# A change to a kernel

A Trainium2 kernel in raw Bass. Each change is traced through the code before it is run; then its result is given, and at the end why.

## The inputs

The reference program's inputs, by name, type and shape:

~~~text
L0_attn_x: float32 [8, 256, 128]
L0_attn_Wqa: float32 [128, 64]
L0_attn_Wqb: float32 [64, 128]
L0_attn_Wkva: float32 [128, 32]
L0_attn_Wkvb: float32 [32, 64]
L0_attn_Wout: float32 [128, 128]
L0_attn_bout: float32 [128]
L0_ffn_wqkv: float32 [2, 128, 1536]
L0_ffn_q_scale: float32 [2, 64]
L0_ffn_k_scale: float32 [2, 64]
L0_ffn_wo: float32 [2, 512, 128]
L0_ffn_ln_g: float32 [2, 128]
L0_ffn_ln_b: float32 [2, 128]
L0_ffn_w1: float32 [2, 128, 682]
L0_ffn_b1: float32 [2, 682]
L0_ffn_w2: float32 [2, 341, 128]
L0_ffn_b2: float32 [2, 128]
~~~

## The kernel

This version passes the check below. Parts that the changes do not touch are left out, as marked.

~~~python
import numpy as np
import concourse.bass as bass
from concourse import mybir
from contextlib import ExitStack
FP32 = mybir.dt.float32
BF16 = mybir.dt.bfloat16
ALU = mybir.AluOpType
ACT = mybir.ActivationFunctionType
AX = mybir.AxisListType
PARTS = 128
BATCH, SEQ, DIM = 8, 256, 128
TILES = SEQ // PARTS
A_HEADS, A_KV = 16, 4
A_D = DIM // A_HEADS
A_GROUP = A_HEADS // A_KV
A_QL, A_KVL = 64, 32
A_QK = A_HEADS + A_KV
A_SCALE = A_D ** -0.5
SPLIT = 3
A_STACK = SPLIT * SPLIT * A_D
DEPTH, HEADS, HD = 2, 8, 64
WINDOW = 64
INNER = HEADS * HD
PAIRS = HEADS // 2
QK_SCALE = 8.0
HID = int(DIM * 4 * 2 / 3)
HCH = [(c, min(PARTS, HID - c)) for c in range(0, HID, PARTS)]
NCH = len(HCH)
GROUPS = BATCH // 2
GT = 2 * TILES
EPS = 1e-5
TINY = 1e-24
NEG = -1e30
C_ID = 0
C_MA = C_ID + PARTS
# ... lines 36 to 38 left out
C_RA = C_MB1 + B1K
C_RB = C_RA + 2 * TILES * A_D
C_END = C_RB + 2 * TILES * 2 * HD
def shape_constants():
# ... lines 43 to 65 left out
    for n, (lo, hi) in enumerate(((cos, cos), (-sin, sin))):
        tab = np.concatenate([lo, hi], 1)
        both = np.stack([tab * np.tile(scale, 2), tab / np.tile(scale, 2)], 1).astype(f)
# ... lines 69 to 71 left out
ONE = 1
class Own:
    def __init__(self, eng, sem, per):
        self.eng, self.sem, self.per, self.n, self.base = eng, sem, per, 0, 0
    def begin(self, index):
        self.base, self.n = index * self.per, 0
    def end(self):
        assert self.n == self.per, (self.sem.name, self.n, self.per)
    def step(self, ins):
        self.n += 1
        ins.then_inc(self.sem, 1)
        self.eng.wait_ge(self.sem, self.base + self.n)
def build_program(nc, a, out):
    ctx = ExitStack()
    with ctx:
        def sb(name, shape, dt=FP32):
            return ctx.enter_context(nc.sbuf_tensor(name, shape, dt))
        def pb(name, shape, dt=FP32):
            return ctx.enter_context(nc.psum_tensor(name, shape, dt))
        def sem(name):
            return ctx.enter_context(nc.semaphore(name))
# ... lines 93 to 111 left out
        A_W = DIM + 2 * A_KV * A_D
# ... lines 113 to 184 left out
        bank = [pb(f"bank{i}", [PARTS, 1024]) for i in range(4)]
# ... lines 186 to 189 left out
        def S(name):
            if name not in names:
                names[name] = sem(name)
            return names[name]
        block = ctx.enter_context(nc.Block())
        def plain(eng):
            eng.sem_inc(S("plain"), 1)
        def full(i):
            return bank[i // 2][:, (i % 2) * 512:(i % 2) * 512 + 512]
        sc_a = [bank[0], bank[1]]
        USES_A = [(0, 0, 8), (1, 0, 4), (1, 4, 4), (0, 8, 8), (1, 8, 4), (1, 12, 4)]
        NUA = len(USES_A)
# ... lines 202 to 204 left out
        def keys_a(qt):
            return (qt + 1) * PARTS
        def p_slice_a(qt, h):
            return p_a[:, h, 0:PARTS] if qt == 0 else p_a[:, h, PARTS:PARTS + SEQ]
        USES_B = [(0, (0, 2, 4, 6)), (0, (1, 3, 5, 7)), (1, (0, 2)), (1, (1, 3)), (1, (4, 6)), (1, (5, 7))]
        NUB = len(USES_B)
# ... lines 211 to 214 left out
        def keys_b(qt):
            return PARTS if qt == 0 else B1K
        def p_slice_b(par, qt, h):
            return p_b0[par][:, h, :] if qt == 0 else p_b1[par][:, h, WINDOW:SEQ]
        def done(x, per, first):
            return per * x if first else per * (x - 1)
        lnf = [full(0), full(1)]
        up = [[full(2), full(3)], [full(4), full(5)]]
# ... lines 223 to 261 left out
        FFN_LOADS = 1 + 3 * NCH + 3
        @block.tensor
        def _(t):
            for name in ("a_xnT a_qkv a_st a_sc a_pT a_pv a_oT a_y a_h0T b_qk b_vp b_trT b_sc b_pT b_pv b_y f_h f_ty f_up "
                         "f_down").split():
                t.sem_inc(S(name), ONE)
# ... lines 268 to 274 left out
            t.wait_ge(S("consts_cast"), 1)
            def a_norm_t(b, first=False):
                t.wait_ge(S("a_xn"), ONE + b + 1)
                if not first:
                    t.wait_ge(S("a_h0T_out"), ONE + b - 1)
                for n in range(TILES):
                    m = t.transpose(misc_a[:, n * PARTS:(n + 1) * PARTS], xn[:, n, :], ident)
                m.then_inc(S("a_xnT"), 1)
            def a_proj(b):
                t.wait_ge(S("a_xnT_out"), ONE + b + 1)
                for n in range(TILES):
                    m = t.matmul(misc_a[:, n * A_W:(n + 1) * A_W], xnT[:, n * PARTS:(n + 1) * PARTS], w_a[:, :],
                                 start=True, stop=True)
                m.then_inc(S("a_qkv"), 1)
# ... lines 289 to 356 left out
                if more:
                    t.wait_ge(S("a_rope"), ONE + b + 2)
                else:
                    t.wait_ge(S("a_h0T_out"), ONE + b)
                for n in range(TILES):
                    m = t.transpose(misc_a[:, n * PARTS:(n + 1) * PARTS], o_a[:, n, :], ident)
                m.then_inc(S("a_oT"), 1)
                t.wait_ge(S("a_oT_out"), ONE + b + 1)
                for n in range(TILES):
                    m = t.matmul(misc_a[:, n * DIM:(n + 1) * DIM], oT_a[:, n * PARTS:(n + 1) * PARTS], wout[:, :],
                                 start=True, stop=True)
                m.then_inc(S("a_y"), 1)
            def a_h0(b):
                t.wait_ge(S("a_h0"), ONE + b + 1)
                for n in range(TILES):
                    m = t.transpose(misc_a[:, n * PARTS:(n + 1) * PARTS], z_a[:, n, :], ident)
                m.then_inc(S("a_h0T"), 1)
            def a_body(b, more):
                a_scores(b, 0)
                a_scores(b, 1)
                if more:
                    a_norm_t(b + 1)
                a_scores(b, 2)
                a_scores(b, 3)
                if more:
                    a_proj(b + 1)
                for h in range(4):
                    a_turn_p(b, h)
                    if h >= 1:
                        a_values(b, h - 1)
                a_scores(b, 4)
                for h in range(4, 8):
                    a_turn_p(b, h)
                    a_values(b, h - 1)
                a_scores(b, 5)
                for h in range(8, A_HEADS):
                    a_turn_p(b, h)
                    a_values(b, h - 1)
                a_values(b, A_HEADS - 1)
                if more:
                    a_stack_t(b + 1)
                a_out(b, more)
                a_h0(b)
            t.wait_ge(S("w_ready"), 2)
            a_norm_t(0, first=True)
            a_proj(0)
            a_stack_t(0)
            with t.Fori(0, BATCH - 1) as b:
                a_body(b, True)
            a_body(BATCH - 1, False)
            def b_proj(i, n):
                if n == 0:
                    t.wait_ge(S("b_hT"), ONE + 2 * i + 2)
                    t.wait_ge(S("b_trT_out"), ONE + 4 * i)
                else:
                    t.wait_ge(S("b_rot"), ONE + 2 * i + 1)
                for c in range(2):
                    m = t.matmul(pj[:, c * INNER:(c + 1) * INNER], hT[:, n * PARTS:(n + 1) * PARTS],
                                 wqkv[:, c * INNER:(c + 1) * INNER], start=True, stop=True)
                m.then_inc(S("b_qk"), 1)
            def b_v(i):
                t.wait_ge(S("b_rot"), ONE + 2 * i + 2)
                for n in range(TILES):
                    m = t.matmul(pj[:, n * INNER:(n + 1) * INNER], hT[:, n * PARTS:(n + 1) * PARTS],
                                 wqkv[:, 2 * INNER:3 * INNER], start=True, stop=True)
                    m.then_inc(S("b_vp"), 1)
            def b_turn_qk(i, n):
                t.wait_ge(S("b_qkr"), ONE + 2 * i + n + 1)
                for c in range(2):
                    if n == 0:
                        t.wait_ge(S("b_v"), ONE + 2 * i + c + 1)
                    else:
                        t.wait_ge(S("b_trT_out"), ONE + 4 * i + c + 1)
                    for p in range(PAIRS):
                        m = t.transpose(pj[:, c * 512 + p * PARTS:c * 512 + (p + 1) * PARTS],
                                        rc[:, n, c, p * PARTS:(p + 1) * PARTS], ident)
                    m.then_inc(S("b_trT"), 1)
            def b_scores(x, par, u):
                qt, heads = USES_B[u]
                nk = keys_b(qt)
                if u == 0:
                    t.wait_ge(S("b_trT_out"), ONE + 4 * x + 4)
                t.wait_ge(S("b_exp"), ONE + x * NUB + (u - 2 if u >= 2 else 0))
                dst = sc_b[u % 3]
                mask = mask_b0[:, :, :] if qt == 0 else mask_b1[:, :, :]
                k0, k1 = (0, PARTS) if qt == 0 else (WINDOW, SEQ)
                t.matmul(dst[:, 0:len(heads) * nk], ident_h[:, :], mask.rearrange("p a b -> p (a b)"),
                         start=True, stop=False, skip_group_check=True)
                for n, h in enumerate(heads):
                    r = (h % 2) * HD
                    m = t.matmul(dst[:, n * nk:(n + 1) * nk],
                                 qkT[par][r:r + HD, 0, h // 2, qt * PARTS:(qt + 1) * PARTS],
                                 qkT[par][r:r + HD, 1, h // 2, k0:k1], start=False, stop=True,
                                 skip_group_check=True)
                m.then_inc(S("b_sc"), 1)
            def b_turn_p(i, par, h):
                t.wait_ge(S("b_p"), ONE + i * HEADS + h + 1)
                t.wait_ge(S("b_pT_act" if h % 2 == 0 else "b_pT_dve"), ONE + i * (HEADS // 2) + h // 2)
                dst = pt_b[h % 2]
                t.transpose(dst[:, 0:PARTS], p_b0[par][:, h, :], ident)
                for kb in range(2):
                    m = t.transpose(dst[:, (kb + 1) * PARTS:(kb + 2) * PARTS],
                                    p_b1[par][:, h, kb * PARTS:(kb + 1) * PARTS], ident)
                m.then_inc(S("b_pT"), 1)
            def b_values(i, par, p):
                t.wait_ge(S("b_pT_act"), ONE + i * (HEADS // 2) + p + 1)
                t.wait_ge(S("b_pT_dve"), ONE + i * (HEADS // 2) + p + 1)
                if p == 0:
                    t.wait_ge(S("b_x"), ONE + i)
                if p == 2:
                    t.wait_ge(S("b_o"), ONE + 2 * i + 1)
                for kb in range(2):
                    q0 = kb * PARTS
                    for k in range(2):
                        h = 2 * p + k
                        src = pT_b[:, h % 4, 0:SEQ] if kb == 0 else pT_b[:, h % 4, SEQ:SEQ + PARTS]
                        m = t.matmul(ov_b[k * HD:(k + 1) * HD, (p % 2) * SEQ + q0:(p % 2) * SEQ + SEQ],
                                     v_b[par][:, kb, h * HD:(h + 1) * HD], src, start=(kb == 0), stop=(kb == 1),
                                     skip_group_check=True)
                m.then_inc(S("b_pv"), 1)
            def b_out(i):
                t.wait_ge(S("b_o"), ONE + 2 * i + 2)
                for p in range(PAIRS):
                    m = t.matmul(ov_b[:, 0:SEQ], wo[:, p, :], oT_b[:, p, :], start=(p == 0), stop=(p == PAIRS - 1))
                m.then_inc(S("b_y"), 1)
            def b_step(i, par, one, two):
                nxt = 1 - par
                if one:
                    b_v(i + 1)
                b_turn_p(i, par, 0)
                b_turn_p(i, par, 1)
                if one:
                    b_turn_qk(i + 1, 0)
                b_values(i, par, 0)
                b_turn_p(i, par, 2)
                b_turn_p(i, par, 3)
                if one:
                    b_turn_qk(i + 1, 1)
                b_values(i, par, 1)
                if one:
                    b_scores(i + 1, nxt, 0)
                if two:
                    b_proj(i + 2, 0)
                if one:
                    b_scores(i + 1, nxt, 1)
                b_turn_p(i, par, 4)
                b_turn_p(i, par, 5)
                if one:
                    b_scores(i + 1, nxt, 2)
                b_values(i, par, 2)
                b_turn_p(i, par, 6)
                b_turn_p(i, par, 7)
                if one:
                    b_scores(i + 1, nxt, 3)
                b_values(i, par, 3)
                if two:
                    b_proj(i + 2, 1)
                if one:
                    b_scores(i + 1, nxt, 4)
                b_out(i)
                if one:
                    b_scores(i + 1, nxt, 5)
            def f_norm_t(i):
                t.wait_ge(S("f_hT"), ONE + 4 * i + 4)
                t.wait_ge(S("f_y"), ONE + i)
                for n in range(GT):
                    m = t.transpose(lnf[0][:, n * PARTS:(n + 1) * PARTS], hTf[:, n // TILES, (n % TILES) * PARTS:(n % TILES + 1) * PARTS], ident)
                m.then_inc(S("f_h"), 1)
            def f_back_t(i):
                t.wait_ge(S("f_y"), ONE + i + 1)
                t.wait_ge(S("f_yT"), ONE + i)
                for n in range(GT):
                    m = t.transpose(lnf[1][:, n * PARTS:(n + 1) * PARTS], yf[:, n, :], ident)
                m.then_inc(S("f_ty"), 1)
            def f_up(i, c):
                if c == 0:
                    t.wait_ge(S("f_yT"), ONE + i + 1)
                h0, n = HCH[c]
                use = i * NCH + c
                if c < 2:
                    t.wait_ge(S("f_act"), ONE + i * NCH)
                else:
                    t.wait_ge(S("f_act"), ONE + i * NCH + c - 1)
                for half in range(2):
                    col = (1 - half) * HID + h0
                    m = t.matmul(up[half][c % 2][0:n, :], w1[:, col:col + n], yfT[:, :], start=True, stop=True)
                    m.then_inc(S("f_up"), 1)
            def f_down(i, c):
                h0, n = HCH[c]
                t.wait_ge(S("f_act"), ONE + i * NCH + c + 1)
                if c == 0:
                    t.wait_ge(S("f_x"), ONE + i)
                m = t.matmul(down[:, :], w2[0:n, c, :], act[0:n, c, :], start=(c == 0), stop=(c == NCH - 1))
                if c == NCH - 1:
                    m.then_inc(S("f_down"), 1)
            def f_body(i, more):
                f_up(i, 0)
                f_up(i, 1)
                if more:
                    f_norm_t(i + 1)
                f_up(i, 2)
                f_down(i, 0)
                f_down(i, 1)
                f_down(i, 2)
                if more:
                    f_back_t(i + 1)
            with t.Fori(0, DEPTH) as l:
                i0 = l * BATCH
                t.wait_ge(ld_att, l * 64 + 64)
                t.wait_ge(S("a_h0T_out"), ONE + BATCH)
                t.wait_ge(S("f_x"), ONE + l * GROUPS)
                b_proj(i0, 0)
                b_proj(i0, 1)
                b_v(i0)
                b_turn_qk(i0, 0)
                b_turn_qk(i0, 1)
                b_proj(i0 + 1, 0)
                b_proj(i0 + 1, 1)
                for u in range(NUB):
                    b_scores(i0, 0, u)
                with t.Fori(0, (BATCH - 2) // 2) as j:
                    b_step(i0 + 2 * j, 0, True, True)
# ... lines 579 to 582 left out
                t.wait_ge(ld_ffn, (l + 1) * (16 * FFN_LOADS))
                t.wait_ge(S("b_x"), ONE + i0 + BATCH)
                f_norm_t(g0)
                f_back_t(g0)
# ... lines 587 to 596 left out
        def _(s):
            for name in ("a_xnT_out a_st_out a_exp a_pT_act a_oT_out a_h0T_out b_hT b_sq b_v b_trT_out b_exp b_pT_act b_o "
                         "f_hT f_yT f_gate").split():
                s.sem_inc(S(name), ONE)
# ... lines 601 to 607 left out
            def a_xnT(b):
                s.wait_ge(S("a_xnT"), ONE + b + 1)
                s.wait_ge(S("a_qkv"), ONE + b)
                s.activation(xnT[:, :], misc_a[:, 0:SEQ], ACT.Copy).then_inc(S("a_xnT_out"), 1)
            def a_stack_out(b):
                k = 0
                for n in range(TILES):
                    for h0 in range(0, A_QK, 8):
                        hs = min(8, A_QK - h0)
                        s.wait_ge(S("a_st"), ONE + b * 6 + k + 1)
                        if k == 0:
                            s.wait_ge(S("a_sc"), ONE + b * NUA)
                        src = pt_a[k % 2].bitcast(BF16)[0:A_STACK, 0:hs * PARTS].rearrange("p (h q) -> p h q", h=hs)
                        s.activation(qkT_a[:, h0:h0 + hs, n * PARTS:(n + 1) * PARTS], src, ACT.Copy)\
                            .then_inc(S("a_st_out"), 1)
                        k += 1
            def a_exp(b, u):
                qt, h0, nh = USES_A[u]
                s.wait_ge(S("a_sc"), ONE + b * NUA + u + 1)
                s.wait_ge(S("a_nm"), ONE + b * NUA + u + 1)
                if u == 0:
                    s.wait_ge(S("a_pT"), ONE + b * A_HEADS)
                nk = keys_a(qt)
                for i in range(nh):
                    m = s.activation(p_slice_a(qt, h0 + i), sc_a[u % 2][:, i * nk:(i + 1) * nk], ACT.Exp,
                                     bias=nm_a[:, qt, h0 + i:h0 + i + 1], scale=A_SCALE,
                                     accum_out=sum_a[:, qt, h0 + i:h0 + i + 1])
                m.then_inc(S("a_exp"), 1)
            def a_pT_out(b, h):
                s.wait_ge(S("a_pT"), ONE + b * A_HEADS + h + 1)
                if h >= 4:
                    s.wait_ge(S("a_pv"), ONE + b * A_HEADS + h - 3)
                s.activation(pT_a[:, h % 4, :], pt_a[h % 2][:, 0:PARTS + SEQ], ACT.Copy).then_inc(S("a_pT_act"), 1)
            def a_tail(b):
                s.wait_ge(S("a_oT"), ONE + b + 1)
                s.activation(oT_a[:, :], misc_a[:, 0:SEQ], ACT.Copy).then_inc(S("a_oT_out"), 1)
                s.wait_ge(S("a_h0T"), ONE + b + 1)
                s.activation(xT[:, bass.ds(b, 1), :].rearrange("p o s -> p (o s)"), misc_a[:, 0:SEQ], ACT.Copy)\
                    .then_inc(S("a_h0T_out"), 1)
# ... lines 647 to 660 left out
                    a_pT_out(b, h)
                if more:
                    a_stack_out(b + 1)
                a_tail(b)
            a_xnT(0)
            a_stack_out(0)
            with s.Fori(0, BATCH - 1) as b:
                a_body(b, True)
            a_body(BATCH - 1, False)
            def b_hT(i, b):
                s.wait_ge(S("b_vp"), ONE + 2 * i)
                src = xT[:, bass.ds(b, 1), :].rearrange("p o s -> p (o s)")
                s.activation(hT[0:64, :], src[0:64, :], ACT.Copy).then_inc(S("b_hT"), 1)
                s.activation(hT[64:128, 1:SEQ], src[64:128, 0:SEQ - 1], ACT.Copy).then_inc(S("b_hT"), 1)
            def b_sq(i, n):
                s.wait_ge(S("b_qk"), ONE + 2 * i + n + 1)
                s.wait_ge(S("b_ss"), ONE + 2 * i + n)
                s.activation(sq[:, :, :].rearrange("p c n -> p (c n)"), pj[:, :], ACT.Square).then_inc(S("b_sq"), 1)
            def b_v(x, par, first=False):
                for n in range(TILES):
                    s.wait_ge(S("b_vp"), ONE + 2 * x + n + 1)
                    if n == 0:
                        s.wait_ge(S("b_pv"), ONE + done(x, PAIRS, first))
                    s.activation(v_b[par][:, n, :], pj[:, n * INNER:(n + 1) * INNER], ACT.Copy).then_inc(S("b_v"), 1)
            def b_qkT(x, par, n, first=False):
                for c in range(2):
                    s.wait_ge(S("b_trT"), ONE + 4 * x + 2 * n + c + 1)
                    if n == 0 and c == 0:
                        s.wait_ge(S("b_sc"), ONE + done(x, NUB, first))
                    s.activation(qkT[par][:, c, :, n * PARTS:(n + 1) * PARTS],
                                 pj[:, c * 512:(c + 1) * 512].rearrange("p (a q) -> p a q", a=PAIRS),
                                 ACT.Copy).then_inc(S("b_trT_out"), 1)
            def b_exp(x, par, u, first=False):
                qt, heads = USES_B[u]
                s.wait_ge(S("b_sc"), ONE + x * NUB + u + 1)
                s.wait_ge(S("b_nm"), ONE + x * NUB + u + 1)
                if u == 0:
                    s.wait_ge(S("b_pT"), ONE + done(x, HEADS, first))
                nk = keys_b(qt)
                for n, h in enumerate(heads):
                    m = s.activation(p_slice_b(par, qt, h), sc_b[u % 3][:, n * nk:(n + 1) * nk], ACT.Exp,
                                     bias=nm_b[par][:, qt, h:h + 1], scale=r_q8[par][:, qt, h:h + 1],
                                     accum_out=sum_b[par][:, qt, h:h + 1])
                m.then_inc(S("b_exp"), 1)
            def b_pT_out(i, h):
                s.wait_ge(S("b_pT"), ONE + i * HEADS + h + 1)
                if h >= 4:
                    s.wait_ge(S("b_pv"), ONE + i * PAIRS + h // 2 - 1)
                s.activation(pT_b[:, h % 4, :], pt_b[h % 2][:, 0:PARTS + SEQ], ACT.Copy).then_inc(S("b_pT_act"), 1)
            def b_o(i, k):
                s.wait_ge(S("b_pv"), ONE + i * PAIRS + 2 * k + 2)
                s.wait_ge(S("b_y"), ONE + i)
                s.activation(oT_b[:, 2 * k:2 * k + 2, :], ov_b[:, :].rearrange("p (a q) -> p a q", a=2), ACT.Copy)\
                    .then_inc(S("b_o"), 1)
            def b_step(i, b, par, one, two):
                nxt = 1 - par
                if one:
                    b_v(i + 1, nxt)
                b_pT_out(i, 0)
                if one:
                    b_qkT(i + 1, nxt, 0)
                b_pT_out(i, 2)
                if one:
                    b_qkT(i + 1, nxt, 1)
                if two:
                    b_hT(i + 2, b + 2)
                if one:
                    b_exp(i + 1, nxt, 0)
                if two:
                    b_sq(i + 2, 0)
                b_pT_out(i, 4)
                b_o(i, 0)
                if one:
                    b_exp(i + 1, nxt, 1)
                b_pT_out(i, 6)
                if one:
                    b_exp(i + 1, nxt, 2)
                    b_exp(i + 1, nxt, 3)
                b_o(i, 1)
                if two:
                    b_sq(i + 2, 1)
                if one:
                    b_exp(i + 1, nxt, 4)
                    b_exp(i + 1, nxt, 5)
            def f_hT(i, g):
                s.wait_ge(S("f_h"), ONE + i)
                src = xT[:, bass.ds(g * 2, 2), :]
                for n in range(2):
                    s.activation(hTf[0:64, n, :], src[0:64, n, :], ACT.Copy).then_inc(S("f_hT"), 1)
                    s.activation(hTf[64:128, n, 1:SEQ], src[64:128, n, 0:SEQ - 1], ACT.Copy).then_inc(S("f_hT"), 1)
            def f_yT(i):
                s.wait_ge(S("f_ty"), ONE + i + 1)
                s.wait_ge(S("f_up"), ONE + i * (2 * NCH))
                s.activation(yfT[:, :], lnf[1], ACT.Identity, bias=ln_b[:, 0:1], scale=ln_g[:, 0:1])\
                    .then_inc(S("f_yT"), 1)
            def f_gate(i, c):
                h0, n = HCH[c]
                s.wait_ge(S("f_up"), ONE + i * (2 * NCH) + 2 * c + 1)
                s.wait_ge(S("f_act"), ONE + i * NCH)
                s.activation(gate[0:n, c, :], up[0][c % 2][0:n, :], ACT.Gelu, bias=b1[0:n, 1, c:c + 1])\
                    .then_inc(S("f_gate"), 1)
            def f_body(i, g, more):
                if more:
                    f_hT(i + 1, g + 1)
                for c in range(NCH):
                    f_gate(i, c)
                if more:
                    f_yT(i + 1)
            with s.Fori(0, DEPTH) as l:
                i0 = l * BATCH
                s.wait_ge(S("b_zero"), 2)
                s.wait_ge(S("f_x"), ONE + l * GROUPS)
                s.wait_ge(S("a_h0T_out"), ONE + BATCH)
                b_hT(i0, 0)
                b_sq(i0, 0)
                b_sq(i0, 1)
                b_v(i0, 0, first=True)
                b_qkT(i0, 0, 0, first=True)
                b_qkT(i0, 0, 1, first=True)
                b_hT(i0 + 1, 1)
                b_sq(i0 + 1, 0)
                b_sq(i0 + 1, 1)
                for u in range(NUB):
                    b_exp(i0, 0, u, first=True)
                with s.Fori(0, (BATCH - 2) // 2) as j:
                    b_step(i0 + 2 * j, 2 * j, 0, True, True)
                    b_step(i0 + 2 * j + 1, 2 * j + 1, 1, True, True)
                b_step(i0 + (BATCH - 2), BATCH - 2, 0, True, False)
                b_step(i0 + (BATCH - 1), BATCH - 1, 1, False, False)
                g0 = l * GROUPS
                s.wait_ge(ld_ffn, (l + 1) * (16 * FFN_LOADS))
                s.wait_ge(S("b_x"), ONE + i0 + BATCH)
                f_hT(g0, 0)
                f_yT(g0)
                with s.Fori(0, GROUPS - 1) as g:
# ... lines 796 to 798 left out
        def _(v):
            for name in ("a_ve a_xn a_rope a_nm a_pT_dve a_o a_ve2 a_h0 b_tab b_ss b_n2 b_rot b_r8 b_scq b_mx b_nm b_inv "
                         "b_p b_pT_dve b_x f_st f_mv f_ve f_y f_act f_x").split():
                v.sem_inc(S(name), ONE)
            v.memset(minus_half[:, :], -0.5).then_inc(S("half"), 1)
# ... lines 804 to 819 left out
            def bcast_heads(x, n, h, d):
                return x.unsqueeze(2).broadcast_to([PARTS, n, h, d])
# ... lines 822 to 834 left out
            def a_norm(b):
                src = x_all[:, bass.ds(b, 1), :, :].rearrange("p o t d -> p (o t) d")
                v.wait_ge(S("a_rs"), ONE + b + 1)
                v.wait_ge(S("a_xnT"), ONE + b)
                for n in range(TILES):
                    m = v.tensor_scalar(xn[:, n, :], src[:, n, :], mv[:, n, 0:1], rs1[:, n:n + 1],
                                        ALU.subtract, ALU.mult)
                m.then_inc(S("a_xn"), 1)
            def a_rope(b):
                v.wait_ge(S("a_qkv"), ONE + b + 1)
                v.wait_ge(S("a_sum"), ONE + b)
                v.wait_ge(S("a_v"), ONE + b)
                qkv = misc_a[:, 0:TILES * A_W].rearrange("p (t w) -> p t w", t=TILES)
                w = A_QK * A_D
                qk = qkv[:, :, 0:w].rearrange("p t (h d) -> p t h d", d=A_D)
                v.tensor_tensor(rope_c[:, :, :, :], qk, bcast_heads(cos_a, TILES, A_QK, A_D), ALU.mult)
                for k in range(2):
                    v.tensor_tensor(rope_s[:, :, :, k::2], qk[:, :, :, 1 - k::2],
                                    bcast_heads(sin_a[:, :, k::2], TILES, A_QK, A_D // 2), ALU.mult)
                v.tensor_copy(v_new[:, :, :], qkv[:, :, w:A_W]).then_inc(S("a_rope"), 1)
            def a_max(b, u):
                qt, h0, nh = USES_A[u]
                v.wait_ge(S("a_sc"), ONE + b * NUA + u + 1)
                if u == 0:
                    v.wait_ge(S("a_exp"), ONE + b * NUA)
                nk = keys_a(qt)
                own_s.step(v.tensor_reduce(mx_a[:, qt, h0:h0 + nh], sc_a[u % 2][:, :].rearrange("p (h k) -> p h k", k=nk),
                                           AX.X, ALU.max))
                v.tensor_scalar(nm_a[:, qt, h0:h0 + nh], mx_a[:, qt, h0:h0 + nh], -A_SCALE, None, ALU.mult)\
                    .then_inc(S("a_nm"), 1)
            def a_pT_out(b, h):
                v.wait_ge(S("a_pT"), ONE + b * A_HEADS + h + 1)
                if h >= 4:
                    v.wait_ge(S("a_pv"), ONE + b * A_HEADS + h - 3)
                v.tensor_copy(pT_a[:, h % 4, :], pt_a[h % 2][:, 0:PARTS + SEQ]).then_inc(S("a_pT_dve"), 1)
            def a_o(b):
                v.wait_ge(S("a_exp"), ONE + b * NUA + NUA)
                own_s.step(v.reciprocal(inv_a[:, :, :], sum_a[:, :, :]))
                v.wait_ge(S("a_pv"), ONE + b * A_HEADS + A_HEADS)
                v.wait_ge(S("a_oT"), ONE + b)
                m = v.tensor_tensor(o_a[:, :, :].rearrange("p t (h d) -> p t h d", d=A_D),
                                    ov_a[:, 0:TILES * DIM].rearrange("p (t h d) -> p t h d", t=TILES, d=A_D),
                                    inv_a[:, :, :].unsqueeze(3).broadcast_to([PARTS, TILES, A_HEADS, A_D]), ALU.mult)
                m.then_inc(S("a_o"), 1)
# ... lines 879 to 903 left out
                    else:
                        for n in range(TILES):
                            m = v.tensor_scalar(z_a[:, n, :], z_a[:, n, :], mv2[:, n, 0:1], rs2[:, n:n + 1],
                                                ALU.subtract, ALU.mult)
                        m.then_inc(S("a_h0"), 1)
                own_t.end()
            def a_body(b, more):
                own_s.begin(b)
                a_max(b, 0)
                if more:
                    a_stats(b + 1, ld_x)
                a_max(b, 1)
                if more:
                    a_norm(b + 1)
                a_max(b, 2)
                a_max(b, 3)
                if more:
                    a_rope(b + 1)
                a_pT_out(b, 1)
                a_pT_out(b, 3)
                a_max(b, 4)
                a_pT_out(b, 5)
                a_pT_out(b, 7)
                a_max(b, 5)
                for h in range(9, A_HEADS, 2):
                    a_pT_out(b, h)
                a_o(b)
                a_tail(b)
            v.wait_ge(S("half"), 1)
            a_stats(0, ld_x0)
            a_norm(0)
            a_rope(0)
            with v.Fori(0, BATCH - 1) as b:
                a_body(b, True)
            a_body(BATCH - 1, False)
            def l_tables(l):
                v.wait_ge(ld_att, l * 64 + 64)
                v.wait_ge(S("b_rot"), ONE + l * (BATCH * TILES))
                for n in range(TILES):
                    v.tensor_tensor(tab_c[:, n, :, :], rot_raw[:, 0, n, :, :], scales[:, :, :], ALU.mult)
                    for k in range(2):
                        o = slice(k * (HD // 2), (k + 1) * (HD // 2))
                        p = slice((1 - k) * (HD // 2), (2 - k) * (HD // 2))
                        m = v.tensor_tensor(tab_s[:, n, :, o], rot_raw[:, 1, n, :, o], scales[:, :, p], ALU.mult)
                m.then_inc(S("b_tab"), 1)
                v.wait_ge(S("b_tab"), ONE + l + 1)
            def b_norms(i, n):
                v.wait_ge(S("b_sq"), ONE + 2 * i + n + 1)
                v.wait_ge(S("b_r"), ONE + 2 * i)
                v.tensor_reduce(ss[:, n, :], sq[:, :, :].rearrange("p c (h d) -> p (c h) d", d=HD), AX.X, ALU.add)\
                    .then_inc(S("b_ss"), 1)
                v.wait_ge(S("b_ss"), ONE + 2 * i + n + 1)
                v.tensor_scalar(ss[:, n, :], ss[:, n, :], TINY, None, ALU.max).then_inc(S("b_n2"), 1)
            def b_rot(i, n):
                v.wait_ge(S("b_trT"), ONE + 4 * i)
                v.wait_ge(S("b_qkr"), ONE + 2 * i)
                src = pj[:, :].rearrange("p (c h d) -> p c h d", c=2, d=HD)
                v.tensor_tensor(rc[:, n, :, :].rearrange("p c (h d) -> p c h d", d=HD), src,
                                tab_c[:, n, :, :].unsqueeze(2).broadcast_to([PARTS, 2, HEADS, HD]), ALU.mult)
                dst = rs[:, n, :, :].rearrange("p c (h d) -> p c h d", d=HD)
                for k in range(2):
                    o = slice(k * (HD // 2), (k + 1) * (HD // 2))
                    p = slice((1 - k) * (HD // 2), (2 - k) * (HD // 2))
                    m = v.tensor_tensor(dst[:, :, :, o], src[:, :, :, p],
                                        tab_s[:, n, :, o].unsqueeze(2).broadcast_to([PARTS, 2, HEADS, HD // 2]), ALU.mult)
                m.then_inc(S("b_rot"), 1)
            def b_r8(x, par, first=False):
                v.wait_ge(S("b_r"), ONE + 2 * x + 2)
                v.wait_ge(S("b_exp"), ONE + done(x, NUB, first))
                v.tensor_scalar(r_q8[par][:, :, :], r_qk[:, :, 0:HEADS], QK_SCALE, None, ALU.mult)\
                    .then_inc(S("b_r8"), 1)
            def b_max(x, par, u):
                qt, heads = USES_B[u]
                nk = keys_b(qt)
                v.wait_ge(S("b_sc"), ONE + x * NUB + u + 1)
                hs = slice(heads[0], heads[-1] + 1, 2)
                v.tensor_reduce(mx_b[par][:, qt, hs],
                                sc_b[u % 3][:, 0:len(heads) * nk].rearrange("p (h k) -> p h k", k=nk),
                                AX.X, ALU.max).then_inc(S("b_mx"), 1)
                v.wait_ge(S("b_mx"), ONE + x * NUB + u + 1)
                v.scalar_tensor_tensor(out=nm_b[par][:, qt, hs], in0=mx_b[par][:, qt, hs], scalar=-1.0,
                                       in1=r_q8[par][:, qt, hs], op0=ALU.mult, op1=ALU.mult).then_inc(S("b_nm"), 1)
            def b_probs(i, par, k):
                v.wait_ge(S("b_exp"), ONE + i * NUB + (4 if k == 0 else 6))
                h0 = 4 * k
                v.reciprocal(inv_b[par][:, :, h0:h0 + 4], sum_b[par][:, :, h0:h0 + 4]).then_inc(S("b_inv"), 1)
                v.wait_ge(S("b_inv"), ONE + 2 * i + k + 1)
                for h in range(h0, h0 + 4):
                    for qt in range(2):
                        m = v.tensor_scalar(p_slice_b(par, qt, h), p_slice_b(par, qt, h),
                                            inv_b[par][:, qt, h:h + 1], None, ALU.mult)
                    m.then_inc(S("b_p"), 1)
            def b_pT_out(i, h):
                v.wait_ge(S("b_pT"), ONE + i * HEADS + h + 1)
                if h >= 4:
                    v.wait_ge(S("b_pv"), ONE + i * PAIRS + h // 2 - 1)
                v.tensor_copy(pT_b[:, h % 4, :], pt_b[h % 2][:, 0:PARTS + SEQ]).then_inc(S("b_pT_dve"), 1)
            def b_x(i, b):
                v.wait_ge(S("b_y"), ONE + i + 1)
                x = xT[:, bass.ds(b, 1), :].rearrange("p o s -> p (o s)")
                v.tensor_tensor(x, ov_b[:, 0:SEQ], x, ALU.add).then_inc(S("b_x"), 1)
            def b_step(i, b, par, one, two):
                nxt = 1 - par
                b_probs(i, par, 0)
                b_pT_out(i, 1)
                b_probs(i, par, 1)
                b_pT_out(i, 3)
                if one:
                    b_max(i + 1, nxt, 0)
                if two:
                    b_norms(i + 2, 0)
                    b_rot(i + 2, 0)
                b_pT_out(i, 5)
                if one:
                    b_max(i + 1, nxt, 1)
                    b_max(i + 1, nxt, 2)
                b_pT_out(i, 7)
                if one:
                    b_max(i + 1, nxt, 3)
                if two:
                    b_norms(i + 2, 1)
                    b_rot(i + 2, 1)
                if one:
                    b_max(i + 1, nxt, 4)
                    b_max(i + 1, nxt, 5)
                b_x(i, b)
                if two:
                    b_r8(i + 2, par)
            def f_stats(i):
                v.wait_ge(S("f_h"), ONE + i + 1)
                for n in range(GT):
                    m = v.bn_stats(stf[:, n, :], lnf[0][:, n * PARTS:(n + 1) * PARTS])
                m.then_inc(S("f_st"), 1)
                v.wait_ge(S("f_st"), ONE + i + 1)
                plain(v)
                for n in range(GT):
                    m = v.bn_aggr(mvf[:, n, :], stf[:, n, :])
                m.then_inc(S("f_mv"), 1)
                v.wait_ge(S("f_mv"), ONE + i + 1)
                v.tensor_scalar(vef[:, :], mvf[:, :, 1], EPS, None, ALU.add).then_inc(S("f_ve"), 1)
            def f_norm(i):
                v.wait_ge(S("f_rs"), ONE + i + 1)
                v.wait_ge(S("f_ty"), ONE + i)
                for n in range(GT):
                    m = v.tensor_scalar(yf[:, n, :], lnf[0][:, n * PARTS:(n + 1) * PARTS], mvf[:, n, 0:1],
                                        rsf[:, n:n + 1], ALU.subtract, ALU.mult)
                m.then_inc(S("f_y"), 1)
            def f_act(i, c):
                h0, n = HCH[c]
                v.wait_ge(S("f_up"), ONE + i * (2 * NCH) + 2 * c + 2)
                v.wait_ge(S("f_gate"), ONE + i * NCH + c + 1)
                v.wait_ge(S("f_down"), ONE + i)
                v.scalar_tensor_tensor(out=act[0:n, c, :], in0=up[1][c % 2][0:n, :], scalar=b1[0:n, 0, c:c + 1],
                                       in1=gate[0:n, c, :], op0=ALU.add, op1=ALU.mult).then_inc(S("f_act"), 1)
            def f_x(i, g):
                v.wait_ge(S("f_down"), ONE + i + 1)
                x = xT[:, bass.ds(g * 2, 2), :].rearrange("p o s -> p (o s)")
                v.scalar_tensor_tensor(out=x, in0=down[:, :], scalar=b2[:, 0:1], in1=x, op0=ALU.add, op1=ALU.add)\
                    .then_inc(S("f_x"), 1)
            def f_body(i, g, more):
                f_act(i, 0)
                f_act(i, 1)
                if more:
                    f_stats(i + 1)
                f_act(i, 2)
                if more:
                    f_norm(i + 1)
                f_x(i, g)
            with v.Fori(0, DEPTH) as l:
                i0 = l * BATCH
                l_tables(l)
                for x, par in ((i0, 0), (i0 + 1, 1)):
                    for n in range(TILES):
                        b_norms(x, n)
                        b_rot(x, n)
                    b_r8(x, par, first=(par == 0))
                for u in range(NUB):
                    b_max(i0, 0, u)
                with v.Fori(0, (BATCH - 2) // 2) as j:
                    b_step(i0 + 2 * j, 2 * j, 0, True, True)
                    b_step(i0 + 2 * j + 1, 2 * j + 1, 1, True, True)
                b_step(i0 + (BATCH - 2), BATCH - 2, 0, True, False)
                b_step(i0 + (BATCH - 1), BATCH - 1, 1, False, False)
                g0 = l * GROUPS
                v.wait_ge(ld_ffn, (l + 1) * (16 * FFN_LOADS))
                f_stats(g0)
                f_norm(g0)
                with v.Fori(0, GROUPS - 1) as g:
                    f_body(g0 + g, g, True)
                f_body(g0 + (GROUPS - 1), GROUPS - 1, False)
            for g in range(GROUPS):
                v.wait_ge(S("last_t"), g + 1)
                for n in range(GT):
                    m = v.bn_stats(stl[:, g, n, :], full(g)[:, n * PARTS:(n + 1) * PARTS])
            m.then_inc(S("last_st"), 1)
            v.wait_ge(S("last_st"), 1)
            for g in range(GROUPS):
                for n in range(GT):
                    m = v.bn_aggr(mvl[:, g, n, :], stl[:, g, n, :])
            m.then_inc(S("last_mv"), 1)
            v.wait_ge(S("last_mv"), 1)
            v.tensor_scalar(vel[:, :], mvl[:, :, :, 1].rearrange("p g t -> p (g t)"), EPS, None, ALU.add)\
                .then_inc(S("last_ve"), 1)
            v.wait_ge(S("last_rs"), 1)
            for g in range(GROUPS):
                for n in range(GT):
                    m = v.tensor_scalar(xl[:, g, n, :], full(g)[:, n * PARTS:(n + 1) * PARTS], mvl[:, g, n, 0:1],
                                        rsl[:, g * GT + n:g * GT + n + 1], ALU.subtract, ALU.mult)
                m.then_inc(S("last_n"), 1)
                v.wait_ge(S("last_n"), g + 1)
                v.tensor_tensor(xl[:, g, :, :], xl[:, g, :, :],
                                x_all[:, 2 * g:2 * g + 2, :, :].rearrange("p b t d -> p (b t) d"), ALU.add)\
                    .then_inc(S("last_done"), 1)
        @block.gpsimd
        def _(g):
            for name in ("a_rs a_sum a_stack a_v a_rs2 b_r b_add b_qkr f_rs").split():
                g.sem_inc(S(name), ONE)
            g.wait_ge(S("half"), 1)
            def a_rs(b):
                g.wait_ge(S("a_ve"), ONE + b + 1)
                g.tensor_tensor(rs1[:, :], ve[:, :], minus_half[:, 0:TILES], ALU.pow).then_inc(S("a_rs"), 1)
            def a_split(b):
                own.begin(b)
                g.wait_ge(S("a_rope"), ONE + b + 1)
                g.wait_ge(S("a_st"), ONE + b * 6)
                g.tensor_tensor(rest[:, :, :, :], rope_c[:, :, :, :], rope_s[:, :, :, :], ALU.add)\
                    .then_inc(S("a_sum"), 1)
                g.wait_ge(S("a_sum"), ONE + b + 1)
                plain(g)
                for i in range(SPLIT):
                    for n in range(TILES):
                        for h0, h1, dst in ((0, A_HEADS, stack[:, n, 0:A_HEADS, i, :, :]),
                                            (A_HEADS, A_QK, stack[:, n, A_HEADS:A_QK, :, i, :])):
                            m = g.tensor_copy(dst, rest[:, n, h0:h1, :].unsqueeze(2)
                                              .broadcast_to([PARTS, h1 - h0, SPLIT, A_D]))
# ... lines 1139 to 1148 left out
            def a_v(b):
                g.wait_ge(S("a_rope"), ONE + b + 1)
                g.wait_ge(S("a_pv"), ONE + b * A_HEADS)
                plain(g)
                g.tensor_copy(v_a[:, :, :], v_new[:, :, :]).then_inc(S("a_v"), 1)
            def a_rs2(b):
                for k in range(2):
                    g.wait_ge(S("a_ve2"), ONE + 2 * b + k + 1)
                    g.tensor_tensor(rs2[:, :], ve2[:, :], minus_half[:, 0:TILES], ALU.pow).then_inc(S("a_rs2"), 1)
# ... lines 1158 to 1167 left out
            def b_norm(i, n):
                g.wait_ge(S("b_n2"), ONE + 2 * i + n + 1)
                g.wait_ge(S("b_r8"), ONE + i)
                g.tensor_tensor(r_qk[:, n, :], ss[:, n, :], minus_half[:, :], ALU.pow).then_inc(S("b_r"), 1)
                g.wait_ge(S("b_rot"), ONE + 2 * i + n + 1)
                g.tensor_tensor(rc[:, n, :, :], rc[:, n, :, :], rs[:, n, :, :], ALU.add).then_inc(S("b_add"), 1)
                g.wait_ge(S("b_add"), ONE + 2 * i + n + 1)
                k = rc[:, n, 1, :].rearrange("p (h d) -> p h d", d=HD)
                g.tensor_tensor(k, k, r_qk[:, n, HEADS:2 * HEADS].unsqueeze(2).broadcast_to([PARTS, HEADS, HD]),
                                ALU.mult).then_inc(S("b_qkr"), 1)
# ... lines 1178 to 1187 left out
_INS = ["L0_attn_x", "L0_attn_Wqa", "L0_attn_Wqb", "L0_attn_Wkva", "L0_attn_Wkvb", "L0_attn_Wout", "L0_attn_bout",
        "L0_ffn_wqkv", "L0_ffn_q_scale", "L0_ffn_k_scale", "L0_ffn_wo", "L0_ffn_ln_g", "L0_ffn_ln_b", "L0_ffn_w1",
        "L0_ffn_b1", "L0_ffn_w2", "L0_ffn_b2"]
def kernel(**inputs):
# ... lines 1192 to 1197 left out
    for name in _INS:
        x = _np.ascontiguousarray(inputs[name])
        arrays[f"in_{name}_dram"] = x
        args[name] = nc.dram_tensor(f"in_{name}_dram", x.shape, _mybir.dt.from_np(x.dtype), kind="ExternalInput").ap()
    arrays["consts_dram"] = shape_constants()
    args["consts"] = nc.dram_tensor("consts_dram", arrays["consts_dram"].shape, _mybir.dt.float32,
                                    kind="ExternalInput").ap()
    out = nc.dram_tensor("out_dram", (BATCH, SEQ, DIM), _mybir.dt.float32, kind="ExternalOutput").ap()
# ... lines 1206 to 1209 left out
~~~

## The check

Each version is built for the chip and then run in the instruction-level simulator with its race detector on. The run must end, and the outputs must be finite and agree with the reference within bounds. A version can fail by a data race, a semaphore race, a deadlock, NaN or inf, wrong values, a read of memory that it has not written, or a refusal by the build. The simulator fills memory that was never written with NaN and refuses most reads of bytes that still belong to an earlier tile.

## Change 1, to the kernel above

~~~diff
--- before.py
+++ after.py
@@ -410,12 +410,14 @@
                     t.wait_ge(S("b_trT_out"), ONE + 4 * i)
                 else:
                     t.wait_ge(S("b_rot"), ONE + 2 * i + 1)
+                    t.wait_ge(S("b_sq"), ONE + 2 * i + 1)
                 for c in range(2):
                     m = t.matmul(pj[:, c * INNER:(c + 1) * INNER], hT[:, n * PARTS:(n + 1) * PARTS],
                                  wqkv[:, c * INNER:(c + 1) * INNER], start=True, stop=True)
                 m.then_inc(S("b_qk"), 1)
             def b_v(i):
                 t.wait_ge(S("b_rot"), ONE + 2 * i + 2)
+                t.wait_ge(S("b_sq"), ONE + 2 * i + 2)
                 for n in range(TILES):
                     m = t.matmul(pj[:, n * INNER:(n + 1) * INNER], hT[:, n * PARTS:(n + 1) * PARTS],
                                  wqkv[:, 2 * INNER:3 * INNER], start=True, stop=True)
@@ -481,40 +483,37 @@
                 m.then_inc(S("b_y"), 1)
             def b_step(i, par, one, two):
                 nxt = 1 - par
-                if one:
-                    b_v(i + 1)
                 b_turn_p(i, par, 0)
                 b_turn_p(i, par, 1)
                 if one:
-                    b_turn_qk(i + 1, 0)
+                    b_v(i + 1)
                 b_values(i, par, 0)
                 b_turn_p(i, par, 2)
                 b_turn_p(i, par, 3)
                 if one:
-                    b_turn_qk(i + 1, 1)
+                    b_turn_qk(i + 1, 0)
                 b_values(i, par, 1)
-                if one:
-                    b_scores(i + 1, nxt, 0)
-                if two:
-                    b_proj(i + 2, 0)
-                if one:
-                    b_scores(i + 1, nxt, 1)
                 b_turn_p(i, par, 4)
                 b_turn_p(i, par, 5)
                 if one:
-                    b_scores(i + 1, nxt, 2)
+                    b_turn_qk(i + 1, 1)
                 b_values(i, par, 2)
                 b_turn_p(i, par, 6)
                 b_turn_p(i, par, 7)
-                if one:
+                if two:
+                    b_proj(i + 2, 0)
+                b_values(i, par, 3)
+                if one:
+                    b_scores(i + 1, nxt, 0)
+                    b_scores(i + 1, nxt, 1)
+                b_out(i)
+                if one:
+                    b_scores(i + 1, nxt, 2)
                     b_scores(i + 1, nxt, 3)
-                b_values(i, par, 3)
                 if two:
                     b_proj(i + 2, 1)
                 if one:
                     b_scores(i + 1, nxt, 4)
-                b_out(i)
-                if one:
                     b_scores(i + 1, nxt, 5)
             def f_norm_t(i):
                 t.wait_ge(S("f_hT"), ONE + 4 * i + 4)
@@ -714,29 +713,24 @@
                     .then_inc(S("b_o"), 1)
             def b_step(i, b, par, one, two):
                 nxt = 1 - par
+                b_pT_out(i, 0)
                 if one:
                     b_v(i + 1, nxt)
-                b_pT_out(i, 0)
+                b_pT_out(i, 2)
                 if one:
                     b_qkT(i + 1, nxt, 0)
-                b_pT_out(i, 2)
+                b_pT_out(i, 4)
+                b_o(i, 0)
                 if one:
                     b_qkT(i + 1, nxt, 1)
+                b_pT_out(i, 6)
                 if two:
                     b_hT(i + 2, b + 2)
-                if one:
-                    b_exp(i + 1, nxt, 0)
-                if two:
                     b_sq(i + 2, 0)
-                b_pT_out(i, 4)
-                b_o(i, 0)
-                if one:
-                    b_exp(i + 1, nxt, 1)
-                b_pT_out(i, 6)
-                if one:
-                    b_exp(i + 1, nxt, 2)
-                    b_exp(i + 1, nxt, 3)
                 b_o(i, 1)
+                if one:
+                    for u in range(4):
+                        b_exp(i + 1, nxt, u)
                 if two:
                     b_sq(i + 2, 1)
                 if one:
@@ -957,6 +951,7 @@
             def b_rot(i, n):
                 v.wait_ge(S("b_trT"), ONE + 4 * i)
                 v.wait_ge(S("b_qkr"), ONE + 2 * i)
+                v.wait_ge(S("b_qk"), ONE + 2 * i + n + 1)
                 src = pj[:, :].rearrange("p (c h d) -> p c h d", c=2, d=HD)
                 v.tensor_tensor(rc[:, n, :, :].rearrange("p c (h d) -> p c h d", d=HD), src,
                                 tab_c[:, n, :, :].unsqueeze(2).broadcast_to([PARTS, 2, HEADS, HD]), ALU.mult)
@@ -1004,31 +999,32 @@
                 v.tensor_tensor(x, ov_b[:, 0:SEQ], x, ALU.add).then_inc(S("b_x"), 1)
             def b_step(i, b, par, one, two):
                 nxt = 1 - par
-                b_probs(i, par, 0)
                 b_pT_out(i, 1)
                 b_probs(i, par, 1)
-                b_pT_out(i, 3)
-                if one:
+                for h in (3, 5, 7):
+                    b_pT_out(i, h)
+                if two:
+                    b_rot(i + 2, 0)
+                if one:
+                    b_r8(i + 1, nxt)
                     b_max(i + 1, nxt, 0)
+                    b_max(i + 1, nxt, 1)
+                b_x(i, b)
+                if one:
+                    b_max(i + 1, nxt, 2)
                 if two:
                     b_norms(i + 2, 0)
-                    b_rot(i + 2, 0)
-                b_pT_out(i, 5)
-                if one:
-                    b_max(i + 1, nxt, 1)
-                    b_max(i + 1, nxt, 2)
-                b_pT_out(i, 7)
                 if one:
                     b_max(i + 1, nxt, 3)
                 if two:
-                    b_norms(i + 2, 1)
                     b_rot(i + 2, 1)
                 if one:
                     b_max(i + 1, nxt, 4)
                     b_max(i + 1, nxt, 5)
-                b_x(i, b)
                 if two:
-                    b_r8(i + 2, par)
+                    b_norms(i + 2, 1)
+                if one:
+                    b_probs(i + 1, nxt, 0)
             def f_stats(i):
                 v.wait_ge(S("f_h"), ONE + i + 1)
                 for n in range(GT):
@@ -1072,13 +1068,14 @@
             with v.Fori(0, DEPTH) as l:
                 i0 = l * BATCH
                 l_tables(l)
-                for x, par in ((i0, 0), (i0 + 1, 1)):
+                for x in (i0, i0 + 1):
                     for n in range(TILES):
+                        b_rot(x, n)
                         b_norms(x, n)
-                        b_rot(x, n)
-                    b_r8(x, par, first=(par == 0))
+                b_r8(i0, 0, first=True)
                 for u in range(NUB):
                     b_max(i0, 0, u)
+                b_probs(i0, 0, 0)
                 with v.Fori(0, (BATCH - 2) // 2) as j:
                     b_step(i0 + 2 * j, 2 * j, 0, True, True)
                     b_step(i0 + 2 * j + 1, 2 * j + 1, 1, True, True)
~~~

### Trace

1. Diff, in order.
- Tensor `b_proj` n=1 and `b_v` gain waits on `b_sq`. Buffer: `pj` (1024 fp32, two banks).
- Tensor `b_step`: reordered. It touches `pj`, `pt_b`, `pT_b`, `ov_b`, `sc_b`, `qkT`.
- Scalar `b_step`: reordered; `b_exp` 0..3 are grouped after `b_o(i,1)`.
- Vector `b_rot` gains a wait on `b_qk`.
- Vector `b_step`: `b_rot` goes before `b_norms`, `b_r8(i+1,nxt)` replaces `b_r8(i+2,par)`, and `b_probs(i+1,nxt,0)` moves to the end.
- Vector prologue: rot before norms, one `b_r8(i0)`, then `b_probs(i0,0,0)`.

2. Waits lost with the moved code. `b_rot` formerly followed `b_norms`, whose `b_sq` wait implied that the projection had landed. Now `v.wait_ge(S("b_qk"), ONE + 2*i + n + 1)` gives that directly. Formerly `b_rot` also implied that Square had read `pj`, so tensor waiting on rot was enough before overwriting. Now `b_proj(i,1)` waits `b_sq >= ONE+2i+1` and `b_v` waits `ONE+2i+2`, so both readers of `pj` precede each overwrite. `b_proj(i,0)` waits `b_trT_out >= ONE+4i`, the last scalar read of `pj` for i-1, which itself comes after rot and sq of i-1.

3. Prologue, layer 0, i0=0 (ONE=1 omitted). Tensor `b_proj(0,0)` gives qk 1. Vector rot(0,0) (trT 0, qkr 0, qk 1) gives rot 1; scalar sq gives 1. Tensor proj(0,1) then passes. Vector norms(0,0) gives ss 1, letting scalar `b_sq(0,1)` pass. rot(0,1) and norms(0,1) follow; `b_v(0)` passes with rot 2, sq 2. Gpsimd norm(0,n) needs r8 >= 0, so r becomes 2 and qkr 2. turn_qk(0) runs, trT 4. Vector rot(1,0) needs trT 4 and qkr 2: met. norms(1,0) needs r 2: met. norms(1,1) needs only r 2 and sq 4; `b_sq(1,1)` needs ss 3, already made.

4. Does gpsimd norm(1,0), which needs r8 >= 1, block vector before `b_r8(0)`? rot(1,1) needs qkr 2 only, not norm(1)'s result. So vector reaches `b_r8(i0,0)`, which needs r 2, and r8 becomes 1. Gpsimd norm(1) then may overwrite `r_qk`. No cycle. Max 0..5 alternates with scores and exp; `b_probs(0,0,0)` needs exp 4 and comes after.

5. r8 counts. One in the prologue and i+1 for i=0..6 gives 8 per layer. norm(i+2) needs r8 >= i+2; step i raises it to i+2 before `b_norms(i+2,0)`. Layer 1: r8(8) waits exp 48; gpsimd norm(8) needs 8, already reached. Parity `nxt` matches i+1: step 0 writes `r_q8[1]`.

6. Middle trip, step i=2. Tensor turn_p0/1 need b_p 17 and 18, made by probs(2,0) at the end of step 1. b_v(3) needs rot 8 and sq 8, made in step 1. Scalar pT0, then b_v(3) (pv >= 8, values of step 1). Vector pT1, probs(2,1) (exp 18), pT3. values0 needs pT_act 9, pT_dve 9, b_x 2: made. turn_qk(3,0) needs qkr 7; gpsimd norm(3,0) needed r8 3, made in step 1. values1 needs act 10, dve 10. turn_p4/5 follow; scalar pT4 needs pv 9. Tensor turn_qk(3,1) needs trT_out 13 and 14 from scalar qkT(3,0), which precedes pT4. values2 needs b_o 5: scalar `b_o(2,0)` needs pv 10 and precedes qkT(3,1). No crossing.

7. Rest of that trip. turn_p6/7 let scalar pT6 and vector pT7 run. `b_proj(4,0)` needs hT 10: scalar `b_hT(4)` follows pT6 and needs vp 8, made by b_v(3). It also needs trT_out 16: made. `b_sq(4,0)` needs ss 8, made. values3 needs act 12 and dve 12, neither behind proj. scores0/1 need exp 18. `b_out(2)` needs b_o 6, which scalar reaches before exp. Vector rot(4,0) needs trT 16, qkr 8, qk 9; then r8(3), max0, max1, and `b_x(2)` waits y 3 from `b_out`, after only scores0/1. scores2 needs exp 18. max2, norms(4,0) then need already issued work. scores3 needs exp 19, from max0. proj(4,1) needs rot 9 and sq 9: both already issued.

8. End of trip. Scalar exp3 needs max3; then sq(4,1) needs qk 10 and ss 9, the latter made before max3. Vector rot(4,1) needs qk 10, and tensor's proj(4,1) waits on nothing later. scores4 needs exp 20, scores5 exp 21. max4/5, exp4/5, norms(4,1), and probs(3,0), which needs exp 22. The heads 0..3 lie in uses 0..3, so four exps suffice. Counts agree.

9. Is `r_q8` read too soon? `b_r8(i+1)` is now directly before `b_max(i+1,0)`, and the Trainium skill warns that same-engine read-after-write needs a semaphore. Between them stands `b_max`'s tensor_reduce with `v.wait_ge(S("b_mx"), ...)` before the `scalar_tensor_tensor`. Vector is strict FIFO, and that wait is on an instruction issued after r8; f_stats uses the same form, a wait on the last of GT writes. Scalar's exp reads `r_q8` after `b_nm`, later again. The overwrite of `r_q8[nxt]` waits exp(i-1) through `done(i+1, NUB, False)`.

10. Other overwritten buffers. `rc` and `rs` are protected by trT and qkr in `b_rot`; `sq` by `b_ss`; `p_b` by b_pT; `inv_b` is written and read on vector with `b_inv`, in the order (i,0), (i,1), (i+1,0), matching 2i+k+1. `pT_b` slots 1 and 3 at pT1/pT3 follow transposes that tensor issues after values3 of the previous step, and matmuls finish in order. `ov_b` is held by b_x and b_o.

11. Last trips. Step 6 (one, not two): proj, rot, norms and hT are skipped on every engine alike; r8(7) and probs(7,0) remain. Step 7: vector pT1, probs(7,1), pT3, 5, 7, b_x; scalar and tensor match. The layer-1 table write waits `b_rot` of 16, reached.

12. Question: Square on scalar and `b_rot` on vector now both wait for `b_qk`, neither waits for the other, and both read `pj`, both banks, all quadrants. Nothing orders them. The PSUM page says that scalar and vector reads of one bank × quadrant collide on silicon, reads against reads included. That is a real new hazard on hardware. As data, however, neither writes `pj`, so values do not depend on their order; a race report needs a conflict rule that counts two reads. The printed code does not show whether the check counts them. This stays the one open risk.

13. Weighing. No wait cycle, no unordered write, no wrong count and no unwritten read was found; the new waits on `b_sq` and `b_qk` close exactly the orders that the rot/norms swap removed. The riskiest new access is `b_rot` reading `pj` beside Square; overwriting is closed by `t.wait_ge(S("b_sq"), ONE + 2 * i + 2)` and its sibling, leaving only read against read. The forecast is a pass, with a bank-conflict report as the alternative.

Verdict before the run: it passes the check (chance of passing: 73 in 100).

### Result

The version failed with a data race.

~~~text
PsumBankConflict: PSUM bank conflict (core 0): Activation READ(bank0) and the earlier DVE READ(bank0) both use PSUM bank 0, partitions 0-31, and nothing orders them: the earlier instruction is DVE instruction #420 and engine Activation is only synchronized with DVE instructions through #411.
Prior Instruction I-3099 : DVE TensorTensor out=[dt.float32@rs_set+32:[[2048, 128], [64, 16], [1, 32]]] in=[dt.float32@bank0_set:[[1024, 128], [64, 16], [1, 32]], dt.float32@tab_s_set+32:[[256, 128], [64, 2], [0, 8], [1, 32]]] op=AluOpType.mult  update:S[b_rot]++1
Current Instruction I-2033 : ACT Activation wait:S[b_ss]>=R[Activation_tmp_2024] out=[dt.float32@sq_set:[[1024, 128], [1, 1024]]] in=[dt.float32@bank0_set:[[1024, 128], [1, 1024]], 0, 1, 0] func=ActivationFunctionType.Square  update:S[b_sq]++1
~~~

## Trying a fix

Step 12 found this open read-against-read pair: I-3099, `b_rot` on DVE (#420), and I-2033, Square on Activation (synchronized through #411), share bank 0. A repair must order them; letting rot wait for `b_sq` restores the former order at every use.

~~~diff
--- before.py
+++ after.py
@@ -952,5 +952,5 @@
                 v.wait_ge(S("b_trT"), ONE + 4 * i)
                 v.wait_ge(S("b_qkr"), ONE + 2 * i)
-                v.wait_ge(S("b_qk"), ONE + 2 * i + n + 1)
+                v.wait_ge(S("b_sq"), ONE + 2 * i + n + 1)
                 src = pj[:, :].rearrange("p (c h d) -> p c h d", c=2, d=HD)
                 v.tensor_tensor(rc[:, n, :, :].rearrange("p c (h d) -> p c h d", d=HD), src,
~~~

Each Square waits for `b_qk`, so the new wait covers the projection too and orders both reads in the prologue and in the steps. No cycle is seen: Square n=1 needs `b_norms(i, 0)` and, in a step, max 3, both issued before `b_rot(i, 1)`. Other banks keep ordered users. What remains is a second fault hidden by the first, perhaps one that rests on unprinted gpsimd lines. Chance of passing: 88 in 100.

The patched version passed the check.

The pass confirms that ordering Square before `b_rot` removes the reported conflict and uncovers no second fault in the check; the patched version was not run on a chip. It cures the fault. Rotation still precedes `b_norms`, but its overlap with the Square of the same projection is given up. The Tensor waits on `b_sq` beside waits on `b_rot` are now implied.

## Why change 1 failed

The Trainium skill's PSUM page gives the deciding rule: ScalarE and VectorE may not be in one bank and quadrant at once, even if both only read. In the passing kernel `b_norms` came before `b_rot` on the Vector queue, and its `b_sq` wait held the rotation until Square had finished. On a chip, overlapping reads would raise an error status and mostly return wrong data.

The trace in hindsight. Step 12 found the exact pair and the silicon rule and kept them as an open risk, but discounted them: "neither writes `pj`, so values do not depend on their order". Neither writes `pj`, but the conclusion does not follow, since on the PSUM page colliding reads return wrong data. Whether the check counts two reads was rightly left open, as its printed list names a data race without saying whether two reads can be one; the page's rule was still reason to lean towards a failure before any run.

Step 2 saw half the loss. It noted that `b_rot` had implied a finished Square, but used that only for Tensor's overwrite of `pj`, not for the order of the two reads. Step 13's claim that the new waits "close exactly the orders that the rot/norms swap removed" is therefore false: in the failing version they hold back the overwrite and leave the two reads unordered.

The semaphore values recounted in steps 3 to 8 hold, and the patched version's pass agrees with them. Step 9's conclusion rests on the wait for `b_mx`, the increment of the later `tensor_reduce`, and not on FIFO order alone.

To carry over. When a reorder moves a PSUM read ahead of an instruction whose wait had ordered it after another engine's read of the same bank and quadrant, check that some wait still orders the two reads; on trn2 two reads collide as well.
